# A change to a kernel

A Trainium2 kernel in raw Bass. Each change is traced through the code before it is run; then its result is given, and at the end why.

## The inputs

The reference program's inputs, by name, type and shape:

~~~text
x: float32 [1250, 1024]
src: int32 [21250]
dst: int32 [21250]
edge_weight: float32 [21250]
L0_gnn_bias: float32 [1024]
L0_ffn_router_w: float32 [8, 1024]
L0_ffn_w1: float32 [8, 512, 1024]
L0_ffn_b1: float32 [8, 512]
L0_ffn_w2: float32 [8, 1024, 512]
L0_ffn_b2: float32 [8, 1024]
~~~

## The kernel

This version passes the check below. Parts that the changes do not touch are left out, as marked.

~~~python
from contextlib import ExitStack
import concourse.bass as bass
from concourse import mybir
ALU = mybir.AluOpType
ACT = mybir.ActivationFunctionType
AX = mybir.AxisListType
F32 = mybir.dt.float32
F16 = mybir.dt.float16
I32 = mybir.dt.int32
U32 = mybir.dt.uint32
P = 128
N = 1250
D = 1024
KB = D // P
NE = 21250
E = 8
F = 512
FB = F // P
HALF = 512
EPS = 1e-5
SCALE = 64.0
TILES = (N + P - 1) // P
LAST = N - P
REPEAT = P * TILES - N
WIN = 64
WINS = D // WIN
GRP = 4
LEAST = 3
CHUNKS = (NE + P - 1) // P
NCH = 172
FAR = 2 ** 20
BIG = 512.0
CAP = N // P * P + 2 * P
DUMP = E * CAP
TILES_MAX = (2 * N + E * (P - 1)) // P
TMAX = 32
UNITS = 8
RING = UNITS // 2
MAGIC = 0x5F3759DF
H_ID, H_TRI, H_ONE, H_ONE2, H_IOTA, H_END = 0, 128, 256, 384, 512, 512 + D
S_ID, S_I64, S_I16, S_I8, S_CH, S_EB, S_MASK, S_DUMP, S_IT, S_SC, S_END = (
    0, 128, 192, 208, 216, 220, 228, 238, 258, 290, 291)
class Chain:
    def __init__(self, eng, sem, per):
        self.eng, self.sem, self.per, self.base, self.n = eng, sem, per, 0, 0
    def start(self, index):
        assert self.n in (0, self.per), (self.n, self.per)
        self.base, self.n = index * self.per, 0
    def inc(self, ins):
        self.n += 1
        ins.then_inc(self.sem, 1)
    def link(self, ins):
        self.inc(ins)
        self.eng.wait_ge(self.sem, self.base + self.n)
    def link_apart(self, ins, passed):
        self.link(ins)
        self.eng.sem_inc(passed, 1)
def build_program(nc, x, src, dst, edge_w, bias, router, w1u, w2u, b1, b2, c16, c32, ci, cl, out):
    ctx = ExitStack()
    with ctx:
        def sb(name, shape, dt):
            return ctx.enter_context(nc.sbuf_tensor(name, shape, dt))
        def sem(name):
            return ctx.enter_context(nc.semaphore(name))
        lists = nc.dram_tensor("lists", [DUMP + 4 * P, 4], I32).ap()
        rows = nc.dram_tensor("rows", [N, D], I32).ap()
        acc = nc.dram_tensor("acc", [N + P, D], F32).ap()
        k16 = sb("k16", [P, H_END], F16)
        k32 = sb("k32", [P, S_END], F32)
        kdest = sb("kdest", [P, 4 * TILES], I32)
        slots = sb("slots", [P, 2, 2, UNITS, D], F16)
        wT = slots[:, 1]
        dst1h = slots[:, 0].rearrange("p a b c -> p (a b c)")[:, 0:NCH * WIN].rearrange("p (c n) -> p c n", n=WIN)
        late = sb("late", [P, NCH * 2 * WIN], F16)
        stat = late[:].rearrange("p (c n) -> p c n", n=2 * WIN)
        BCOLS = E * (F + D)
        brow = late[:, 0:BCOLS]
        xs = late[:, BCOLS:BCOLS + 2 * D]
        staging = sb("staging", [P, UNITS, D], F32)
        rows16 = staging[:, RING:UNITS, :].rearrange("p r n -> p (r n)").bitcast(F16).rearrange(
            "p (a h n) -> p a h n", a=2, h=2)
        ring1h = sb("ring1h", [P, 2 * GRP, D], F16)
        x1 = ring1h[:].rearrange("p r n -> p (r n)").bitcast(F32)[:, 0:2 * D].rearrange("p (r n) -> p r n", n=D)
        spare = ring1h[:, GRP:2 * GRP, :].rearrange("p r n -> p (r n)").bitcast(F32)
        quant = spare[:, 0:8 * P].rearrange("p (h q n) -> p h q n", h=2, q=4)
        b12 = spare[0:12, 0:D].bitcast(F16).rearrange("p (a n) -> p a n", a=2)
        tt = spare[0:1, D:D + 2 * TMAX * E].rearrange("p (a i e) -> p a i e", a=2, e=E)
        xin = sb("xin", [P, 2, D], F32)
        xb = sb("xb", [P, 2, D], F32)
# ... lines 90 to 95 left out
        wsum = xln2[:]
        row1 = rows16[:, 0]
        row2 = rows16[:, 1]
        xTs = sb("xTs", [P, 3, 2, KB, P], F16)
        xT = xTs[:, 0:2]
        x2T = xTs[:, 2]
        srcw_flat = xTs[:].rearrange("p a b c d -> p (a b c d)").bitcast(F32)[:, 0:WINS * NCH]
# ... lines 103 to 121 left out
        brow12 = row2[0:12, 0, :].bitcast(F32)
        rw = sb("rw", [P, KB, E], F32)
        rws = sb("rws", [P, KB, 2 * E], F16)
        bn6 = sb("bn6", [P, 2, 2, 6], F32)
        mv = sb("mv", [P, 2, 2], F32)
# ... lines 127 to 148 left out
        ents = sb("ents", [P, 8, 4], I32)
        gidx = sb("gidx", [P, 1], I32)
        dest_i = sb("dest_i", [P, 1], I32)
        psA = ctx.enter_context(nc.psum_tensor("psA", [P, 2, HALF], F32))
        psT = ctx.enter_context(nc.psum_tensor("psT", [P, 2, KB, P], F16))
        psW = ctx.enter_context(nc.psum_tensor("psW", [P, 4, HALF], F32))
        psG = (psA[:].rearrange("p a n -> p (a n)"), psW[:, 2:4, :].rearrange("p a n -> p (a n)"))
        psR = psW[:, 0]
        psK = psW[:, 1]
        psH = psW[:, 2]
        psHT = psW[:, 3].bitcast(F16).rearrange("p (s f n) -> p s f n", s=2, f=FB)
        s = {}
        for name in """k32_in consts_in edges_in biases_in brow_in bcast_in pads_set brow_zero quant_done edges_turned
                       parts_done dst1h_done wtab_done range_turned range_done range_row stat_hi_done stat_lo_done
                       win_merged dve_passed pool_passed act_passed brought wsplit_done xln_done hi1_done lo1_done xb_done t1_done t1_copied
                       gnn_done x1_done stats_done xln2_done hi2_done lo2_done t2_done t2_copied router_done
                       nb_done exp_done gate_done mask_done rank_done slot_done count_done table_done rws_done
                       lists_set b12_lo mcum_zero wsplit_hi gidx_done
                       lo_done hi_done ents_in xs_in xs_done l1_done gelu_done hhi_done hlo_done ht_done ht_copied l2_done
                       y_done dest_done y_added out_done
                       xsT_copied c_edge c_rng c_ln c_rt c_rk c_tab c_row""".split():
            s[name] = sem(name)
        S = s
        src1h_ready = [sem(f"src1h_ready{g}") for g in range(GRP)]
        src1h_used = [sem(f"src1h_used{g}") for g in range(GRP)]
        x_in = [sem(f"x_in{h}") for h in range(2)]
        x1_out = [sem(f"x1_out{h}") for h in range(2)]
        row_out = [sem(f"row_out{h}") for h in range(2)]
        listed = [sem(f"listed{h}") for h in range(2)]
        unit_in = [sem(f"unit_in{r}") for r in range(UNITS)]
        ident = k16[:, H_ID:H_ID + P]
        tri = k16[:, H_TRI:H_TRI + P]
        ones = k16[:, H_ONE:H_ONE + P]
        ones2 = k16[:, H_ONE2:H_ONE2 + P]
        iota1 = k16[:, H_IOTA:H_IOTA + D]
        scale_col = k32[:, S_SC:S_SC + 1]
        ident32 = k32[:, S_ID:S_ID + P]
        def tile_start(t):
            return P * t - REPEAT * (t // (TILES - 1))
        def tiles(body, eng):
            body(0, 0)
            body(1, 1)
            with eng.Fori(1, TILES // 2 - 1) as i:
                body(2 * i, 0)
                body(2 * i + 1, 1)
            for t in range(TILES - 2, TILES + 2):
                body(t, t % 2)
        def within(v, low, high):
            return v if isinstance(v, int) else v.with_bounds(min_val=low, max_val=high)
        def known(t, low):
            return t >= low if isinstance(t, int) else True
        def below(t, high):
            return t < high if isinstance(t, int) else True
        def stats_for(eng, w, stat_group):
            both = eng.value_load(wpack[0:1, 1, bass.ds(w, 1)], min_val=0, max_val=2 ** 12)
            begin, end = within(both >> 6, 0, NCH // GRP), within(both & 63, 0, NCH // GRP)
            with eng.If(end > begin):
                with eng.Fori(begin, end) as g:
                    stat_group(within(g, 0, NCH // GRP - 1))
        def window_range(eng, w):
            v = eng.value_load(wpack[0:1, 0, bass.ds(w, 1)], min_val=2, max_val=2 ** 24)
            return (within((v >> 6) & 255, 0, NCH - LEAST * GRP), within(v & 63, LEAST, NCH // GRP),
                    within(v >> 14, 0, WINS * NCH // GRP))
        block = ctx.enter_context(nc.Block())
        @block.sync
        def _(sp):
            full = NE // P - P
            rest = NE - (P + full) * P
            sp.dma_start(k32[:], c32).then_inc(S["k32_in"], 16)
            for j, a in enumerate((src, dst)):
                sp.dma_start(edge_i[:, 0, j, :], a[0:P * P].rearrange("(c e) -> c e", e=P)).then_inc(S["edges_in"], 16)
            sp.dma_start(edge_f[:, 0, :], edge_w[0:P * P].rearrange("(c e) -> c e", e=P)).then_inc(S["edges_in"], 16)
            sp.wait_ge(S["pads_set"], 1)
            for j, a in enumerate((src, dst)):
                sp.dma_start(edge_i[0:full, 1, j, :],
                             a[P * P:(P + full) * P].rearrange("(c e) -> c e", e=P)).then_inc(S["edges_in"], 16)
                sp.dma_start(edge_i[full:full + 1, 1, j, 0:rest],
                             a[(P + full) * P:NE].rearrange("(c e) -> c e", c=1)).then_inc(S["edges_in"], 16)
            sp.dma_start(edge_f[0:full, 1, :],
                         edge_w[P * P:(P + full) * P].rearrange("(c e) -> c e", e=P)).then_inc(S["edges_in"], 16)
            sp.dma_start(edge_f[full:full + 1, 1, 0:rest],
                         edge_w[(P + full) * P:NE].rearrange("(c e) -> c e", c=1)).then_inc(S["edges_in"], 16)
            sp.dma_start(k16[:], c16).then_inc(S["consts_in"], 16)
            sp.dma_start(kdest[:], ci).then_inc(S["consts_in"], 16)
            sp.dma_start(rw[:], router).then_inc(S["biases_in"], 16)
            sp.dma_start(brow12[0:4, :], b1).then_inc(S["biases_in"], 16)
            sp.dma_start(brow12[4:12, :], b2).then_inc(S["biases_in"], 16)
            for r in range(RING):
                sp.dma_start(staging[:, r, :], w1u[r, :, :]).then_inc(unit_in[r], 16)
            sp.dma_start(lists, cl).then_inc(S["lists_set"], 16)
            def load_x(t):
                sp.wait_ge(S["xb_done"], t - 1)
                sp.wait_ge(S["xln_done"], t - 1)
                sp.dma_start(xin[:, t % 2, :], x[bass.ds(tile_start(t), P), :]).then_inc(x_in[t % 2], 16)
            def load_unit(e, u, place):
                w = w1u if u < 4 else w2u
                sp.dma_start(staging[:, place, :], w[bass.ds(4 * e + u % 4, 1), :, :].rearrange("a p n -> (a p) n")
                             ).then_inc(unit_in[place], 16)
            load_x(2)
            for t in range(TILES + 1):
# ... lines 249 to 255 left out
                if u == TILES - 1:
                    sp.wait_ge(x1_out[1 - u % 2], 16 * (TILES // 2))
                    sp.wait_ge(row_out[1 - u % 2], 16 * (TILES // 2))
                if u >= 0:
                    sp.wait_ge(S["x1_done"], u + 1)
                    sp.dma_start(acc[bass.ds(tile_start(u), P), :], x1[:, u % 2, :]).then_inc(x1_out[u % 2], 16)
                if t + 3 < TILES:
                    load_x(t + 3)
                if u >= 0:
                    sp.wait_ge(S["lo2_done"], u + 1)
                    sp.dma_start(rows[bass.ds(tile_start(u), P), :], row2[:, u % 2, :].bitcast(I32)
                                 ).then_inc(row_out[u % 2], 16)
            sp.wait_ge(S["brow_zero"], 1)
            sp.wait_ge(S["b12_lo"], 1)
            for j in range(2):
                sp.dma_start(brow[32 * j:32 * j + 1, :].rearrange("o (r n) -> o r n", n=D), b12[:, j, :]
                             ).then_inc(S["brow_in"], 16)
            sp.wait_ge(S["t2_done"], TILES)
            for h in range(2):
                sp.wait_ge(row_out[h], 16 * (TILES // 2))
            sp.wait_ge(S["xs_in"], 16)
            for u in range(RING, UNITS):
                load_unit(1, u, u)
            with sp.Fori(2, E) as e:
                for u in range(UNITS):
                    sp.wait_ge(S["lo_done"], UNITS * (e - 1) + u + 1)
                    load_unit(e, u, u)
            tiles_used = sp.value_load(fmisc[0:1, 1, E - 1:E], min_val=E, max_val=TILES_MAX)
# ... lines 284 to 287 left out
        def _(pool):
            pool.memset(edge_i[:, 1], FAR)
            pool.memset(edge_f[:, 1, :], 0.0).then_inc(S["pads_set"], 1)
            pool.memset(ent[:], 0).then_inc(S["mcum_zero"], 1)
            pool.memset(mcum[:, 0, :], 0.0).then_inc(S["mcum_zero"], 1)
            def stat_group(g):
                shape = [P, GRP, WIN]
                pool.tensor_tensor(stat[:, bass.ds(GRP * g, GRP), WIN:2 * WIN], dst1h[:, bass.ds(GRP * g, GRP), :],
                                   whl[:, 1, bass.ds(GRP * g, GRP)].unsqueeze(2).to_broadcast(shape), ALU.mult
                                   ).then_inc(S["stat_lo_done"], GRP)
            def merge(j):
                pool.wait_ge(S["brought"], 2 * j + 2)
                if not isinstance(j, int) or j > 0:
                    pool.wait_ge(S["wsplit_done"], j)
                pool.tensor_tensor(wsum, whigh, wlow, ALU.add).then_inc(S["win_merged"], 1)
            def split_low(j):
                pool.wait_ge(S["wsplit_hi"], j + 1)
                hi = wT[:, 0, bass.ds(j, 1), :].rearrange("p a n -> p (a n)")
                lo = wT[:, 1, bass.ds(j, 1), :].rearrange("p a n -> p (a n)")
                pool.tensor_tensor(lo, wsum, hi, ALU.subtract).then_inc(S["wsplit_done"], 1)
            def low1(t, h):
                pool.wait_ge(S["hi1_done"], t + 1)
                pool.tensor_tensor(row1[:, h, D:2 * D], xln[:], row1[:, h, 0:D], ALU.subtract
                                   ).then_inc(S["lo1_done"], 1)
            def bias_sum(t, h):
                pool.wait_ge(x_in[h], 16 * (t // 2 + 1))
                if known(t, 2):
                    pool.wait_ge(S["x1_done"], t - 1)
                pool.tensor_tensor(xb[:, h, :], xin[:, h, :], biasb[:], ALU.add).then_inc(S["xb_done"], 1)
            pool.wait_ge(S["bcast_in"], 16)
            bias_sum(0, 0)
            low1(0, 0)
# ... lines 320 to 333 left out
                split_low(j)
            def scatter(t, h):
                pool.wait_ge(S["slot_done"], t + 1)
                pool.wait_ge(S["gate_done"], t + 1)
                pool.sem_inc(S["pool_passed"], 1)
                for c in range(2):
                    pool.indirect_dma_start(
                        lists, bass.IndirectOffsetOnAxis(ap=slot_i[:, h, c:c + 1], axis=0), ent[:, h, c, :], None
                    ).then_inc(listed[h], 16)
            def gnn_tile(t, h):
                if below(t, TILES - 1):
                    bias_sum(t + 1, 1 - h)
                if isinstance(t, int) and t == 1:
                    pool.wait_ge(S["gnn_done"], 1)
                    pool.memset(brow, 0.0).then_inc(S["brow_zero"], 1)
                if known(t, 1) and below(t, TILES + 1):
                    low2(t - 1, 1 - h)
                if below(t, TILES - 2):
                    low1(t + 2, h)
                if known(t, 2):
                    scatter(t - 2, h)
            def low2(t, h):
                pool.wait_ge(S["hi2_done"], t + 1)
                pool.tensor_tensor(row2[:, h, D:2 * D], xln2[:], row2[:, h, 0:D], ALU.subtract
                                   ).then_inc(S["lo2_done"], 1)
            pool.wait_ge(S["lists_set"], 16)
            tiles(gnn_tile, pool)
            def gather(i):
                pool.wait_ge(S["ents_in"], 16 * (i + 1))
                if not (isinstance(i, int) and i == 0):
                    pool.wait_ge(S["xs_done"], i)
                    pool.wait_ge(S["xs_in"], 16 * i)
                pool.tensor_copy(gidx[:], ents[:, bass.ds(i & 7, 1), 0:1].rearrange("p a n -> p (a n)")
                                 ).then_inc(S["gidx_done"], 1)
                pool.wait_ge(S["gidx_done"], i + 1)
                pool.sem_inc(S["pool_passed"], 1)
                pool.indirect_dma_start(xs.bitcast(I32), None, rows, bass.IndirectOffsetOnAxis(ap=gidx[:, 0:1], axis=0)
                                        ).then_inc(S["xs_in"], 16)
            for h in range(2):
# ... lines 373 to 380 left out
            def add_rows(i):
                pool.wait_ge(S["y_added"], 16 * i)
                pool.tensor_copy(dest_i[:], ents[:, bass.ds(i & 7, 1), 1:2].rearrange("p a n -> p (a n)")
                                 ).then_inc(S["dest_done"], 1)
                pool.wait_ge(S["dest_done"], i + 1)
                pool.wait_ge(S["y_done"], i + 1)
                pool.sem_inc(S["pool_passed"], 1)
                pool.indirect_dma_start(acc, bass.IndirectOffsetOnAxis(ap=dest_i[:, 0:1], axis=0), yout, None,
                                        compute_op=ALU.add).then_inc(S["y_added"], 16)
# ... lines 390 to 394 left out
        def _(act):
            def norm1(t, h, scales):
                if known(t, 1):
                    act.wait_ge(S["lo1_done"], t)
                act.activation(xln[:], xin[:, h, :], ACT.Identity, bias=scales[:, 1:2], scale=scales[:, 0:1]
                               ).then_inc(S["xln_done"], 1)
                act.wait_ge(S["xln_done"], t + 1)
                if known(t, 2):
                    act.wait_ge(S["t1_done"], t - 1)
                act.copy(row1[:, h, 0:D], xln[:]).then_inc(S["hi1_done"], 1)
            for h in range(2):
                act.dma_start(xin[:, h, :], x[h * P:(h + 1) * P, :]).then_inc(x_in[h], 16)
            act.dma_start(biasb[:], bias.to_broadcast([P, D])).then_inc(S["bcast_in"], 16)
            act.wait_ge(S["stats_done"], 1)
            norm1(0, 0, ab0[:, 0])
# ... lines 410 to 413 left out
            def stat_group(g):
                one4, to4 = dst1h[:, bass.ds(GRP * g, GRP), :], stat[:, bass.ds(GRP * g, GRP), :]
                w4 = whl[:, 0, bass.ds(GRP * g, GRP)]
                for k in range(GRP):
                    ins = act.activation(to4[:, k, 0:WIN], one4[:, k, :], ACT.Copy, scale=w4[:, k:k + 1])
                ins.then_inc(S["stat_hi_done"], GRP)
            def bring(w, h):
                _, groups, before = window_range(act, w)
                act.wait_ge(src1h_used[GRP - 1], before + groups + 2)
                if h == 0 and not (isinstance(w, int) and w == 0):
                    act.wait_ge(S["win_merged"], w // 2)
                here = slice(WIN * h, WIN * h + WIN)
                act.copy(whigh[here], psW[0:WIN, 2 * h:2 * h + 2, :].rearrange("p a n -> p (a n)"))
                act.copy(wlow[here], psW[WIN:2 * WIN, 2 * h:2 * h + 2, :].rearrange("p a n -> p (a n)")
                         ).then_inc(S["brought"], 1)
            def split_high(j):
                act.wait_ge(S["win_merged"], j + 1)
                act.copy(wT[:, 0, bass.ds(j, 1), :].rearrange("p a n -> p (a n)"), wsum).then_inc(S["wsplit_hi"], 1)
# ... lines 432 to 446 left out
            def norm2(t, h, scales):
                if known(t, 1):
                    act.wait_ge(S["lo2_done"], t)
                act.activation(xln2[:], x1[:, h, :], ACT.Identity, bias=scales[:, 1:2], scale=scales[:, 0:1]
                               ).then_inc(S["xln2_done"], 1)
                act.wait_ge(S["xln2_done"], t + 1)
                if known(t, 2):
                    act.wait_ge(row_out[h], 16 * (t // 2))
                act.copy(row2[:, h, 0:D], xln2[:]).then_inc(S["hi2_done"], 1)
            def copy_t2(t):
                act.wait_ge(S["t2_done"], t + 1)
                if known(t, 1):
                    act.wait_ge(S["router_done"], t)
                act.copy(x2T, psT[:]).then_inc(S["t2_copied"], 1)
            def gnn_tile(t, h):
                if known(t, 2) and below(t, TILES):
                    high_unit(t - 2)
                if known(t, 2):
                    copy_t2(t - 2)
                if below(t, TILES + 1):
                    act.wait_ge(S["stats_done"], t + 2)
                if known(t, 1) and below(t, TILES + 1):
                    norm2(t - 1, 1 - h, ab[:, h, :, 1])
                if known(t, 2):
                    act.wait_ge(S["nb_done"], t - 1)
                    if known(t, 3):
                        act.wait_ge(S["gate_done"], t - 2)
                    act.activation(ex[:], m8[:, 1:2], ACT.Exp, bias=nb[:], scale=1.0 / SCALE).then_inc(S["exp_done"], 1)
                if below(t, TILES - 2):
                    norm1(t + 2, h, ab[:, h, :, 0])
            def high_unit(u):
                r = u % RING
                act.wait_ge(unit_in[r], 16 * (u // RING + 1))
                act.activation(slots[:, 0, 0, u, :], staging[:, r, :], ACT.Copy, scale=SCALE).then_inc(S["hi_done"], 1)
# ... lines 481 to 484 left out
            def load_entries(i):
                row = 0 if isinstance(i, int) and i == 0 else act.value_load(
                    ftab[0:1, 1, i:i + 1] if isinstance(i, int) else ftab[0:1, 1, bass.ds(i, 1)], min_val=0,
                    max_val=DUMP + 3 * P)
                if not (isinstance(i, int) and i == 0):
                    act.wait_ge(S["ents_in"], 16 * i)
                act.dma_start(ents[:, bass.ds(i & 7, 1), :].rearrange("p a n -> p (a n)"), lists[bass.ds(row, P), :]
                              ).then_inc(S["ents_in"], 16)
# ... lines 493 to 497 left out
            def gelu(i):
                act.wait_ge(S["l1_done"], i + 1)
                act.activation(hgelu, psH, ACT.Gelu, scale=1.0 / SCALE).then_inc(S["gelu_done"], 1)
                act.wait_ge(S["gelu_done"], i + 1)
                act.copy(hsplit[:, 0, :], hgelu).then_inc(S["hhi_done"], 1)
            def gated(i):
                act.wait_ge(S["l2_done"], i + 1)
                if not (isinstance(i, int) and i == 0):
                    act.wait_ge(S["y_added"], 16 * i)
                act.activation(yout, psA[:].rearrange("p a n -> p (a n)"), ACT.Copy,
                               scale=ents[:, bass.ds(i & 7, 1), 2:3].rearrange("p a n -> p (a n)").bitcast(F32)
                               ).then_inc(S["y_done"], 1)
            def next_weights(i, units):
                fresh = act.value_load(ftab[0:1, 2, bass.ds(i, 1)], min_val=0, max_val=1)
                e = act.value_load(ftab[0:1, 0, bass.ds(i, 1)], min_val=0, max_val=E - 1)
                with act.If(fresh * (E - 1 - e) > 0):
                    for u in units:
                        act.wait_ge(unit_in[u], 16 * e + (48 if u < RING else 16))
                        to = slots[:, bass.ds((e + 1) & 1, 1), 0, u, :].rearrange("p a n -> p (a n)")
                        act.activation(to, staging[:, u, :], ACT.Copy, scale=SCALE).then_inc(S["hi_done"], 1)
# ... lines 518 to 528 left out
        def _(dve):
# ... lines 530 to 535 left out
            def bn(src_tile, kind):
                for b in range(2):
                    c_ln.inc(dve.bn_stats(bn6[:, kind, b, :], src_tile[:, b * HALF:(b + 1) * HALF]))
# ... lines 539 to 564 left out
            L = c_edge.link
            dve.wait_ge(S["edges_in"], 16 * 9)
            dve.wait_ge(S["k32_in"], 16)
            c_edge.start(0)
            L(dve.tensor_scalar(tmp_i, edge_i[:, :, 1, :], 6, None, ALU.arith_shift_right))
# ... lines 570 to 573 left out
            L(dve.tensor_scalar(quant[:, :, 3, :], edge_f, SCALE, None, ALU.mult))
            dve.engine_nop().then_inc(S["quant_done"], 1)
            R = c_rng.link
            c_rng.start(0)
# ... lines 578 to 587 left out
            dve.engine_nop().then_inc(S["range_done"], 1)
            dve.wait_ge(S["edges_turned"], 1)
            L(dve.tensor_copy(eT, psA[:].rearrange("p a n -> p (a n)").rearrange("p (q n) -> p q n", q=4)))
            L(dve.tensor_copy(whi16[:], eT[:, 3, :]))
# ... lines 592 to 598 left out
            filled = [0]
            def R(ins):
                c_rng.inc(ins)
                w = filled[0]
                if w < WINS:
                    c_edge.inc(dve.scalar_tensor_tensor(srcw[:, w, :], eT[:, 0, 0:NCH], float(w), eT[:, 2, 0:NCH],
                                                        ALU.is_equal, ALU.mult))
                    filled[0] += 1
                dve.wait_ge(S["c_rng"], c_rng.base + c_rng.n)
            dve.wait_ge(S["range_turned"], 1)
            R(dve.tensor_reduce(lohiT[:], psT[0:2 * WINS, 0].rearrange("p a n -> p (a n)").bitcast(F32)[:, 0:P], AX.X, ALU.max))
            dve.engine_nop().then_inc(S["range_row"], 1)
            dve.wait_ge(S["range_turned"], 2)
            R(dve.tensor_copy(wrow[:, 0:2, :].rearrange("p a w -> p (a w)"),
                              psT[0:1, 1].rearrange("p a n -> p (a n)").bitcast(F32)[:, 0:2 * WINS]))
            R(dve.scalar_tensor_tensor(wrow[:, 2, :], wrow[:, 0, :], -1.0, wrow[:, 1, :], ALU.mult, ALU.min))
            R(dve.tensor_scalar(wrow[:, 2, :], wrow[:, 2, :], float(NCH - LEAST * GRP), None, ALU.min))
# ... lines 616 to 637 left out
            dve.wait_ge(S["c_edge"], c_edge.base + c_edge.n)
            dve.wait_ge(S["consts_in"], 32)
            def onehots(g, w, c):
                hot4 = ring1h[:, bass.ds(GRP * (g & 1), GRP), :]
                src4 = srcw_flat[:, bass.ds(w * NCH + c, GRP)]
                for k in range(GRP):
                    dve.wait_ge(src1h_used[k], g + 1)
                    dve.tensor_scalar(hot4[:, k, :], iota1, src4[:, k:k + 1], None, ALU.is_equal
                                      ).then_inc(src1h_ready[k], 1)
            def window(w):
                first, groups, before = window_range(dve, w)
                for j in range(LEAST):
                    onehots(before + j, w, within(first + GRP * j, 0, NCH - GRP))
                with dve.If(groups > LEAST):
                    with dve.Fori(LEAST, groups) as j:
                        onehots(before + j, w, within(first + GRP * j, 0, NCH - GRP))
            with dve.Fori(0, WINS // 2) as i:
                window(2 * i)
                window(2 * i + 1)
            dve.wait_ge(S["brought"], WINS)
            dve.wait_ge(S["biases_in"], 48)
            c_tab.start(0)
            T_ = c_tab.link
            T_(dve.tensor_scalar(rws[:, :, 0:E], rw[:], SCALE, None, ALU.mult))
            T_(dve.scalar_tensor_tensor(rws[:, :, E:2 * E], rw[:], SCALE, rws[:, :, 0:E], ALU.mult, ALU.subtract))
            T_(dve.tensor_scalar(b12[:, 0, :], brow12[:], SCALE, None, ALU.mult))
            T_(dve.scalar_tensor_tensor(b12[:, 1, :], brow12[:], SCALE, b12[:, 0, :], ALU.mult, ALU.subtract))
            dve.engine_nop().then_inc(S["rws_done"], 1)
            dve.engine_nop().then_inc(S["b12_lo"], 1)
            def copy_t1(t, h):
                dve.wait_ge(S["t1_done"], t + 1)
                if known(t, 2):
                    dve.wait_ge(S["gnn_done"], t - 1)
                dve.tensor_copy(xT[:, h], psT[:]).then_inc(S["t1_copied"], 1)
            def rank_slots(t, h):
                dve.wait_ge(S["rank_done"], t + 1)
                if known(t, 2):
                    dve.wait_ge(listed[h], 32 * (t // 2))
                c_rk.start(t)
                c_rk.link(dve.tensor_tensor(pos[:, 0, :], psK[:, 0:E], k32[:, S_EB:S_EB + E], ALU.add))
                c_rk.inc(dve.tensor_tensor(pos[:, 1, :], pos[:, 0, :], pick[:, 0, :], ALU.mult))
                c_rk.link(dve.tensor_tensor(pos[:, 2, :], pos[:, 0, :], pick[:, 1, :], ALU.mult))
                c_rk.link(dve.tensor_reduce(slotf[:], pos[:, 1:3, :], AX.X, ALU.add))
                dve.tensor_tensor(slot_i[:, h, :], slotf[:], dump_cols(t), ALU.add).then_inc(S["slot_done"], 1)
            def dump_cols(t):
                return k32[:, bass.ds(2 * t + S_DUMP, 2)]
            def mask_col(t):
                return k32[:, bass.ds(t + S_MASK, 1)]
            def entry_cols(t):
                return kdest[:, bass.ds(4 * t, 4)].rearrange("p (c a) -> p c a", a=2)
            def route(t, h):
                dve.wait_ge(S["router_done"], t + 1)
                c_rt.start(t)
                K = c_rt.link
# ... lines 692 to 712 left out
            def low_unit(t):
                dve.wait_ge(S["hi_done"], t - 1)
                u = t - 2
                hi = slots[:, 0, 0, bass.ds(u, 1), :].rearrange("p a n -> p (a n)")
                lo = slots[:, 0, 1, bass.ds(u, 1), :].rearrange("p a n -> p (a n)")
                st = staging[:, bass.ds(u % RING, 1), :].rearrange("p a n -> p (a n)")
                dve.scalar_tensor_tensor(lo, st, SCALE, hi, ALU.mult, ALU.subtract).then_inc(S["lo_done"], 1)
            def residual(t, h):
                dve.wait_ge(S["gnn_done"], t + 1)
                dve.wait_ge(S["xb_done"], t + 1)
                if known(t, 2):
                    dve.wait_ge(x1_out[h], 16 * (t // 2))
                    dve.wait_ge(S["xln2_done"], t - 1)
                dve.scalar_tensor_tensor(x1[:, h, :], psG[h], 1.0 / SCALE, xb[:, h, :],
                                         ALU.mult, ALU.add).then_inc(S["x1_done"], 1)
            def gnn_tile(t, h):
                one, two = below(t, TILES - 2), known(t, 1) and below(t, TILES + 1)
                if two:
                    residual(t - 1, 1 - h)
                if one or two:
                    c_ln.start(t + 1)
                if one:
                    dve.wait_ge(x_in[h], 16 * (t // 2 + 2))
                    bn(xin[:, h, :], 0)
                if two:
                    dve.wait_ge(S["x1_done"], t)
                    bn(x1[:, 1 - h, :], 1)
                if known(t, 2):
                    dve.wait_ge(S["xln_done"], t if below(t, TILES) and not isinstance(t, int) else min(t, TILES))
                    dve.wait_ge(S["xln2_done"], t - 2 if below(t, TILES + 2) and not isinstance(t, int) else t - 2)
                if one or two:
                    first = 0 if one else 1
                    kinds = 2 if one and two else 1
                    scales(first, kinds, ab[:, h, 0, first:first + kinds], ab[:, h, 1, first:first + kinds])
                if known(t, 2) and below(t, TILES):
                    low_unit(t)
                if known(t, 2):
                    route(t - 2, h)
                if below(t, TILES - 1):
                    copy_t1(t + 1, 1 - h)
                if known(t, 2):
                    rank_slots(t - 2, h)
            dve.wait_ge(S["mcum_zero"], 2)
            copy_t1(0, 0)
            tiles(gnn_tile, dve)
            dve.wait_ge(S["count_done"], 1)
            T_(dve.tensor_copy(cnts[:, 0, :], psR[0:1, 0:E]))
            T_(dve.tensor_scalar(cnts[:, 1, :], cnts[:, 0, :], float(P - 1), None, ALU.add))
            T_(dve.tensor_copy(cnti[:, 0, :], cnts[:, 1, :]))
            T_(dve.tensor_scalar(cnti[:, 0, :], cnti[:, 0, :], 7, None, ALU.arith_shift_right))
            T_(dve.tensor_scalar(cnts[:, 2, :], cnti[:, 0, :], 1.0, None, ALU.max))
            T_(dve.memset(cnts[:, 3, :], 1.0))
            T_(dve.tensor_tensor_scan(cnts[:, 4, :], cnts[:, 3, :], cnts[:, 2, :], 0.0, ALU.mult, ALU.add))
            T_(dve.tensor_copy(fmisc[:, 1, :], cnts[:, 4, :]))
            T_(dve.tensor_scalar(fmisc[:, 2, :], cnts[:, 4, :], -1.0, None, ALU.add))
            T_(dve.tensor_tensor(fmisc[:, 0, :], cnts[:, 0, :], k32[0:1, S_EB:S_EB + E], ALU.add))
# ... lines 769 to 782 left out
            def copy_rows(i):
                dve.wait_ge(S["xs_done"], i + 1)
                dve.tensor_copy(xsT, psT[:]).then_inc(S["xsT_copied"], 1)
            def split_h(i):
                dve.wait_ge(S["hhi_done"], i + 1)
                dve.tensor_tensor(hsplit[:, 1, :], hgelu, hsplit[:, 0, :], ALU.subtract).then_inc(S["hlo_done"], 1)
            def copy_h(i):
                dve.wait_ge(S["ht_done"], i + 1)
                dve.tensor_copy(hT[:, :, 0:FB, :], psHT).then_inc(S["ht_copied"], 1)
# ... lines 792 to 795 left out
            def next_weights(i, units):
                fresh = dve.value_load(ftab[0:1, 2, bass.ds(i, 1)], min_val=0, max_val=1)
                e = dve.value_load(ftab[0:1, 0, bass.ds(i, 1)], min_val=0, max_val=E - 1)
                with dve.If(fresh * (E - 1 - e) > 0):
                    for u in units:
                        dve.wait_ge(S["hi_done"], UNITS * (e + 1) + u + 1)
                        base = slots[:, bass.ds((e + 1) & 1, 1), :, u, :].rearrange("p a s n -> p (a s) n")
                        dve.scalar_tensor_tensor(base[:, 1, :], staging[:, u, :], SCALE, base[:, 0, :],
                                                 ALU.mult, ALU.subtract).then_inc(S["lo_done"], 1)
# ... lines 805 to 811 left out
        def _(pe):
            pe.wait_ge(S["quant_done"], 1)
            turned = psA[:].rearrange("p a n -> p (a n)").rearrange("p (q h n) -> p q h n", q=4, h=2)
            for q in range(4):
                for h in range(2):
                    ins = pe.transpose(turned[:, q, h, :], quant[:, h, q, :], ident32)
            ins.then_inc(S["edges_turned"], 1)
            pe.wait_ge(S["range_done"], 1)
            pe.transpose(psT[0:2 * WINS, 0].rearrange("p a n -> p (a n)").bitcast(F32)[:, 0:P], lohi[:], ident32
                         ).then_inc(S["range_turned"], 1)
            pe.wait_ge(S["range_row"], 1)
            pe.transpose(psT[0:1, 1].rearrange("p a n -> p (a n)").bitcast(F32)[:, 0:2 * WINS], lohiT[:],
                         ident32[0:2 * WINS, 0:2 * WINS]).then_inc(S["range_turned"], 1)
            for k in range(GRP):
                pe.sem_inc(src1h_used[k], 2)
            pe.wait_ge(S["wtab_done"], 1)
            def group(g, c, h, start):
                st4 = stat[:, bass.ds(c, GRP), :]
                hot4 = ring1h[:, bass.ds(GRP * (g & 1), GRP), :]
                pe.wait_ge(S["stat_hi_done"], c + GRP)
                pe.wait_ge(S["stat_lo_done"], c + GRP)
                for k in range(GRP):
                    pe.wait_ge(src1h_ready[k], g + 1)
                    st, hot = st4[:, k, :], hot4[:, k, :]
                    for b in range(2):
                        ins = pe.matmul(psW[:, 2 * h + b, :], st, hot[:, b * HALF:(b + 1) * HALF],
                                        start=(start and k == 0), stop=False, skip_group_check=True)
                    ins.then_inc(src1h_used[k], 1)
            def window(w, h):
                first, groups, before = window_range(pe, w)
                if not isinstance(w, int):
                    pe.wait_ge(S["brought"], w - 1)
                for j in range(LEAST):
                    group(before + j, within(first + GRP * j, 0, NCH - GRP), h, j == 0)
                with pe.If(groups > LEAST):
                    with pe.Fori(LEAST, groups) as j:
                        group(before + j, within(first + GRP * j, 0, NCH - GRP), h, False)
            window(0, 0)
            window(1, 1)
            with pe.Fori(1, WINS // 2) as i:
                window(2 * i, 0)
                window(2 * i + 1, 1)
            def turn(rows, out_t, done):
                for part in range(2):
                    for k in range(KB):
                        ins = pe.transpose(out_t[:, part, k, :], rows[:, part * D + k * P:part * D + (k + 1) * P], ident)
                ins.then_inc(done, 1)
            def turn1(t, h):
                pe.wait_ge(S["lo1_done"], t + 1)
                if known(t, 1):
                    pe.wait_ge(S["t1_copied"], t)
                if known(t, 3):
                    pe.wait_ge(S["t2_copied"], t - 2)
                turn(row1[:, h, :], psT, S["t1_done"])
            def rank(t, h):
                pe.wait_ge(S["mask_done"], t + 1)
                if known(t, 1):
                    pe.wait_ge(S["slot_done"], t)
                pe.matmul(psK[:, 0:E], tri, mk[:, 0, :], start=True, stop=False)
                pe.matmul(psK[:, 0:E], ones, mcum[:, h, :], start=False, stop=True).then_inc(S["rank_done"], 1)
            def turn2(t, h):
                pe.wait_ge(S["lo2_done"], t + 1)
                pe.wait_ge(S["t1_copied"], t + 3 if below(t, TILES - 2) and not isinstance(t, int) else min(t + 3, TILES))
                if known(t, 1):
                    pe.wait_ge(S["t2_copied"], t)
                turn(row2[:, h, :], psT, S["t2_done"])
            def router_mm(t):
                pe.wait_ge(S["t2_copied"], t + 1)
                if known(t, 1):
                    pe.wait_ge(S["mask_done"], t)
                for part in range(2):
                    for k in range(KB):
                        ins = pe.matmul(psR[:, 0:2 * E], x2T[:, part, k, :], rws[:, k, :],
                                        start=(part == 0 and k == 0), stop=(part == 1 and k == KB - 1))
                ins.then_inc(S["router_done"], 1)
            def products(t, h, blocks):
                for k in blocks:
                    for part, wpart in ((0, 0), (0, 1), (1, 0)):
                        for b in range(2):
                            ins = pe.matmul(psG[h][:, b * HALF:(b + 1) * HALF], xT[:, h, part, k, :],
                                            wT[:, wpart, k, b * HALF:(b + 1) * HALF],
                                            start=(k == 0 and part == 0 and wpart == 0), stop=(k == KB - 1 and part == 1))
                if blocks[-1] == KB - 1:
                    ins.then_inc(S["gnn_done"], 1)
            def gnn_tile(t, h):
                now = below(t, TILES)
                if now:
                    pe.wait_ge(S["t1_copied"], t + 1)
                    if known(t, 2):
                        pe.wait_ge(S["x1_done"], t - 1)
                    products(t, h, (0, 1))
                if known(t, 2):
                    turn2(t - 2, h)
                if now:
                    products(t, h, (2, 3))
                if known(t, 2):
                    router_mm(t - 2)
                if below(t, TILES - 1):
                    turn1(t + 1, 1 - h)
                if now:
                    products(t, h, (4, 5))
                if known(t, 2):
                    rank(t - 2, h)
                if now:
                    products(t, h, (6, 7))
            pe.wait_ge(S["wsplit_done"], WINS // 2)
            pe.wait_ge(S["rws_done"], 1)
            turn1(0, 0)
            tiles(gnn_tile, pe)
            pe.wait_ge(S["mask_done"], TILES)
            pe.matmul(psR[:, 0:E], ones, mcum[:, 0, :], start=True, stop=True).then_inc(S["count_done"], 1)
            pe.wait_ge(S["table_done"], 1)
            pe.wait_ge(S["brow_in"], 32)
            last = pe.value_load(fmisc[0:1, 2, E - 1:E], min_val=E - 1, max_val=TILES_MAX - 1)
            def turn_rows(i):
                pe.wait_ge(S["xs_in"], 16 * (i + 1))
                if not (isinstance(i, int) and i == 0):
                    pe.wait_ge(S["xsT_copied"], i)
                turn(xs, psT, S["xs_done"])
            def layer1(i, e):
                pe.wait_ge(S["xsT_copied"], i + 1)
                if not (isinstance(i, int) and i == 0):
                    pe.wait_ge(S["gelu_done"], i)
                pe.wait_ge(S["lo_done"], UNITS * e + RING)
                slot = slots[:, bass.ds(e & 1, 1)].rearrange("p o a b n -> p (o a) b n")
                pe.matmul(psH, ones2, brow[:, bass.ds(e * F, F)], start=True, stop=False)
                for k in range(KB):
                    cols = slice((k % 2) * F, (k % 2) * F + F)
                    for part, wpart in ((0, 0), (0, 1), (1, 0)):
                        ins = pe.matmul(psH, xsT[:, part, k, :], slot[:, wpart, k // 2, cols],
                                        start=False, stop=(k == KB - 1 and part == 1))
                ins.then_inc(S["l1_done"], 1)
            def turn_h(i):
                pe.wait_ge(S["hlo_done"], i + 1)
                if not (isinstance(i, int) and i == 0):
                    pe.wait_ge(S["ht_copied"], i)
                for part in range(2):
                    for f in range(FB):
                        ins = pe.transpose(psHT[:, part, f, :], hsplit[:, part, f * P:(f + 1) * P], ident)
                ins.then_inc(S["ht_done"], 1)
            def layer2(i, e):
                pe.wait_ge(S["ht_copied"], i + 1)
                if not (isinstance(i, int) and i == 0):
                    pe.wait_ge(S["y_done"], i)
                pe.wait_ge(S["lo_done"], UNITS * e + UNITS)
                slot = slots[:, bass.ds(e & 1, 1)].rearrange("p o a b n -> p (o a) b n")
                for b in range(2):
                    pe.matmul(psA[:, b, :], ones2, brow[:, bass.ds(E * F + e * D + b * HALF, HALF)], start=True, stop=False)
                for f in range(FB):
                    for part, wpart in ((0, 0), (0, 1), (1, 0)):
                        for b in range(2):
                            ins = pe.matmul(psA[:, b, :], hT[:, part, f, :], slot[:, wpart, 4 + f, b * HALF:(b + 1) * HALF],
                                            start=False, stop=(f == FB - 1 and part == 1))
                ins.then_inc(S["l2_done"], 1)
            turn_rows(0)
            layer1(0, 0)
# ... lines 968 to 971 left out
                e1 = pe.value_load(ftab[0:1, 0, bass.ds(i + 1, 1)], min_val=0, max_val=E - 1)
                layer1(i + 1, e1)
                turn_rows(i + 2)
                layer2(i, e0)
                turn_h(i + 1)
            layer2(last, E - 1)
def constants(np):
    p = np.arange(P)
    k16 = np.zeros((P, H_END), np.float16)
    k16[:, H_ID:H_ID + P] = np.eye(P)
    k16[:, H_TRI:H_TRI + P] = p[:, None] < p[None, :]
    k16[:, H_ONE:H_ONE + P] = 1
    k16[0, H_ONE2:H_ONE2 + P] = 1
    k16[32, H_ONE2:H_ONE2 + P] = 1
    k16[:, H_IOTA:H_IOTA + D] = np.arange(1, D + 1)
    k32 = np.zeros((P, S_END), np.float32)
    k32[:, S_ID:S_ID + P] = np.eye(P)
    k32[:, S_I64:S_I64 + WIN] = np.arange(WIN)
    k32[:, S_I16:S_I16 + WINS] = np.arange(WINS)
    k32[:, S_I8:S_I8 + E] = np.arange(E)
    for h in range(2):
        k32[:, S_CH + h] = BIG - (p + P * h)
        k32[:, S_CH + 2 + h] = p + P * h + 1
    k32[:, S_EB:S_EB + E] = np.arange(E) * CAP
    k32[:, S_MASK:S_MASK + TILES] = 1
    k32[:REPEAT, S_MASK + TILES - 1] = 0
# ... lines 998 to 1006 left out
    pads[:, 1] = N + np.arange(DUMP + 4 * P) % P
    return k16, k32, kd, pads
def kernel(x, src, dst, edge_weight, L0_gnn_bias, L0_ffn_router_w, L0_ffn_w1, L0_ffn_b1, L0_ffn_w2, L0_ffn_b2):
    import numpy as np
    import concourse.bacc as bacc
    from concourse.bass_utils import run_bass_kernel_spmd
    def lay(a):
        return np.ascontiguousarray(a)
    k16, k32, kd, pads = constants(np)
    w1 = np.asarray(L0_ffn_w1).transpose(0, 2, 1).reshape(E, UNITS // 2, 2, P, F).transpose(0, 1, 3, 2, 4)
    w2 = np.asarray(L0_ffn_w2).transpose(0, 2, 1)
    arrays = {
        "x": lay(x), "src": lay(src), "dst": lay(dst), "edge_w": lay(edge_weight),
        "bias": lay(np.asarray(L0_gnn_bias).reshape(1, D)),
        "router": lay(np.asarray(L0_ffn_router_w).reshape(E, KB, P).transpose(2, 1, 0)),
        "w1u": lay(w1.reshape(E * UNITS // 2, P, 2 * F)), "w2u": lay(w2.reshape(E * FB, P, D)),
        "b1": lay(np.asarray(L0_ffn_b1).reshape(E * F // D, D)), "b2": lay(L0_ffn_b2),
        "c16": k16, "c32": k32, "ci": kd, "cl": pads,
    }
    nc = bacc.Bacc("TRN2", target_bir_lowering=False, num_devices=1)
    args = {name: nc.dram_tensor(name, a.shape, mybir.dt.from_np(a.dtype), kind="ExternalInput").ap()
            for name, a in arrays.items()}
    out = nc.dram_tensor("out", (N, D), F32, kind="ExternalOutput").ap()
# ... lines 1030 to 1033 left out
~~~

## The check

Each version is built for the chip and then run in the instruction-level simulator with its race detector on. The run must end, and the outputs must be finite and agree with the reference within bounds. A version can fail by a data race, a semaphore race, a deadlock, NaN or inf, wrong values, a read of memory that it has not written, or a refusal by the build. The simulator fills memory that was never written with NaN and refuses most reads of bytes that still belong to an earlier tile.

## Change 1, to the kernel above

~~~diff
--- before.py
+++ after.py
@@ -37,7 +37,7 @@
 UNITS = 8
 RING = UNITS // 2
 MAGIC = 0x5F3759DF
-H_ID, H_TRI, H_ONE, H_ONE2, H_IOTA, H_END = 0, 128, 256, 384, 512, 512 + D
+H_ID, H_TRI, H_ONE, H_IOTA, H_END = 0, 128, 256, 384, 384 + D
 S_ID, S_I64, S_I16, S_I8, S_CH, S_EB, S_MASK, S_DUMP, S_IT, S_SC, S_END = (
     0, 128, 192, 208, 216, 220, 228, 238, 258, 290, 291)
 class Chain:
@@ -74,7 +74,7 @@
         late = sb("late", [P, NCH * 2 * WIN], F16)
         stat = late[:].rearrange("p (c n) -> p c n", n=2 * WIN)
         BCOLS = E * (F + D)
-        brow = late[:, 0:BCOLS]
+        brow = late[0:2, 0:BCOLS]
         xs = late[:, BCOLS:BCOLS + 2 * D]
         staging = sb("staging", [P, UNITS, D], F32)
         rows16 = staging[:, RING:UNITS, :].rearrange("p r n -> p (r n)").bitcast(F16).rearrange(
@@ -158,7 +158,7 @@
         psH = psW[:, 2]
         psHT = psW[:, 3].bitcast(F16).rearrange("p (s f n) -> p s f n", s=2, f=FB)
         s = {}
-        for name in """k32_in consts_in edges_in biases_in brow_in bcast_in pads_set brow_zero quant_done edges_turned
+        for name in """k32_in consts_in edges_in biases_in brow_in bcast_in pads_set quant_done edges_turned
                        parts_done dst1h_done wtab_done range_turned range_done range_row stat_hi_done stat_lo_done
                        win_merged dve_passed pool_passed act_passed brought wsplit_done xln_done hi1_done lo1_done xb_done t1_done t1_copied
                        gnn_done x1_done stats_done xln2_done hi2_done lo2_done t2_done t2_copied router_done
@@ -179,7 +179,7 @@
         ident = k16[:, H_ID:H_ID + P]
         tri = k16[:, H_TRI:H_TRI + P]
         ones = k16[:, H_ONE:H_ONE + P]
-        ones2 = k16[:, H_ONE2:H_ONE2 + P]
+        ones2 = k16[0:2, H_ONE:H_ONE + P]
         iota1 = k16[:, H_IOTA:H_IOTA + D]
         scale_col = k32[:, S_SC:S_SC + 1]
         ident32 = k32[:, S_ID:S_ID + P]
@@ -265,10 +265,10 @@
                     sp.wait_ge(S["lo2_done"], u + 1)
                     sp.dma_start(rows[bass.ds(tile_start(u), P), :], row2[:, u % 2, :].bitcast(I32)
                                  ).then_inc(row_out[u % 2], 16)
-            sp.wait_ge(S["brow_zero"], 1)
+            sp.wait_ge(S["gnn_done"], 1)
             sp.wait_ge(S["b12_lo"], 1)
             for j in range(2):
-                sp.dma_start(brow[32 * j:32 * j + 1, :].rearrange("o (r n) -> o r n", n=D), b12[:, j, :]
+                sp.dma_start(brow[j:j + 1, :].rearrange("o (r n) -> o r n", n=D), b12[:, j, :]
                              ).then_inc(S["brow_in"], 16)
             sp.wait_ge(S["t2_done"], TILES)
             for h in range(2):
@@ -343,9 +343,6 @@
             def gnn_tile(t, h):
                 if below(t, TILES - 1):
                     bias_sum(t + 1, 1 - h)
-                if isinstance(t, int) and t == 1:
-                    pool.wait_ge(S["gnn_done"], 1)
-                    pool.memset(brow, 0.0).then_inc(S["brow_zero"], 1)
                 if known(t, 1) and below(t, TILES + 1):
                     low2(t - 1, 1 - h)
                 if below(t, TILES - 2):
@@ -654,6 +651,12 @@
             with dve.Fori(0, WINS // 2) as i:
                 window(2 * i)
                 window(2 * i + 1)
+            def copy_t1(t, h):
+                dve.wait_ge(S["t1_done"], t + 1)
+                if known(t, 2):
+                    dve.wait_ge(S["gnn_done"], t - 1)
+                dve.tensor_copy(xT[:, h], psT[:]).then_inc(S["t1_copied"], 1)
+            copy_t1(0, 0)
             dve.wait_ge(S["brought"], WINS)
             dve.wait_ge(S["biases_in"], 48)
             c_tab.start(0)
@@ -664,11 +667,6 @@
             T_(dve.scalar_tensor_tensor(b12[:, 1, :], brow12[:], SCALE, b12[:, 0, :], ALU.mult, ALU.subtract))
             dve.engine_nop().then_inc(S["rws_done"], 1)
             dve.engine_nop().then_inc(S["b12_lo"], 1)
-            def copy_t1(t, h):
-                dve.wait_ge(S["t1_done"], t + 1)
-                if known(t, 2):
-                    dve.wait_ge(S["gnn_done"], t - 1)
-                dve.tensor_copy(xT[:, h], psT[:]).then_inc(S["t1_copied"], 1)
             def rank_slots(t, h):
                 dve.wait_ge(S["rank_done"], t + 1)
                 if known(t, 2):
@@ -753,7 +751,6 @@
                 if known(t, 2):
                     rank_slots(t - 2, h)
             dve.wait_ge(S["mcum_zero"], 2)
-            copy_t1(0, 0)
             tiles(gnn_tile, dve)
             dve.wait_ge(S["count_done"], 1)
             T_(dve.tensor_copy(cnts[:, 0, :], psR[0:1, 0:E]))
@@ -825,6 +822,18 @@
             for k in range(GRP):
                 pe.sem_inc(src1h_used[k], 2)
             pe.wait_ge(S["wtab_done"], 1)
+            def turn(rows, out_t, done):
+                for part in range(2):
+                    for k in range(KB):
+                        ins = pe.transpose(out_t[:, part, k, :], rows[:, part * D + k * P:part * D + (k + 1) * P], ident)
+                ins.then_inc(done, 1)
+            def turn1(t, h):
+                pe.wait_ge(S["lo1_done"], t + 1)
+                if known(t, 1):
+                    pe.wait_ge(S["t1_copied"], t)
+                if known(t, 3):
+                    pe.wait_ge(S["t2_copied"], t - 2)
+                turn(row1[:, h, :], psT, S["t1_done"])
             def group(g, c, h, start):
                 st4 = stat[:, bass.ds(c, GRP), :]
                 hot4 = ring1h[:, bass.ds(GRP * (g & 1), GRP), :]
@@ -846,23 +855,13 @@
                 with pe.If(groups > LEAST):
                     with pe.Fori(LEAST, groups) as j:
                         group(before + j, within(first + GRP * j, 0, NCH - GRP), h, False)
+            pe.wait_ge(S["consts_in"], 32)
+            turn1(0, 0)
             window(0, 0)
             window(1, 1)
             with pe.Fori(1, WINS // 2) as i:
                 window(2 * i, 0)
                 window(2 * i + 1, 1)
-            def turn(rows, out_t, done):
-                for part in range(2):
-                    for k in range(KB):
-                        ins = pe.transpose(out_t[:, part, k, :], rows[:, part * D + k * P:part * D + (k + 1) * P], ident)
-                ins.then_inc(done, 1)
-            def turn1(t, h):
-                pe.wait_ge(S["lo1_done"], t + 1)
-                if known(t, 1):
-                    pe.wait_ge(S["t1_copied"], t)
-                if known(t, 3):
-                    pe.wait_ge(S["t2_copied"], t - 2)
-                turn(row1[:, h, :], psT, S["t1_done"])
             def rank(t, h):
                 pe.wait_ge(S["mask_done"], t + 1)
                 if known(t, 1):
@@ -912,11 +911,12 @@
                     products(t, h, (4, 5))
                 if known(t, 2):
                     rank(t - 2, h)
+                if isinstance(t, int) and t == 0:
+                    pe.wait_ge(S["wsplit_done"], WINS // 2)
+                    pe.wait_ge(S["rws_done"], 1)
                 if now:
                     products(t, h, (6, 7))
-            pe.wait_ge(S["wsplit_done"], WINS // 2)
-            pe.wait_ge(S["rws_done"], 1)
-            turn1(0, 0)
+            pe.wait_ge(S["wsplit_done"], WINS // 2 - 1)
             tiles(gnn_tile, pe)
             pe.wait_ge(S["mask_done"], TILES)
             pe.matmul(psR[:, 0:E], ones, mcum[:, 0, :], start=True, stop=True).then_inc(S["count_done"], 1)
@@ -981,8 +981,6 @@
     k16[:, H_ID:H_ID + P] = np.eye(P)
     k16[:, H_TRI:H_TRI + P] = p[:, None] < p[None, :]
     k16[:, H_ONE:H_ONE + P] = 1
-    k16[0, H_ONE2:H_ONE2 + P] = 1
-    k16[32, H_ONE2:H_ONE2 + P] = 1
     k16[:, H_IOTA:H_IOTA + D] = np.arange(1, D + 1)
     k32 = np.zeros((P, S_END), np.float32)
     k32[:, S_ID:S_ID + P] = np.eye(P)
~~~

### Trace

1. The diff, in order.
   - H_ONE2 goes, H_IOTA becomes 384 and H_END becomes 384 + D.
   - `brow` shrinks to partitions 0:2 of `late`.
   - `brow_zero` goes.
   - `ones2` becomes rows 0:2 of the H_ONE block.
   - SP waits `gnn_done` 1 instead of `brow_zero`, and the brow DMAs land on partitions 0 and 1 instead of 0 and 32.
   - Pool loses its wait on `gnn_done` and its memset at t = 1.
   - DVE runs `copy_t1(0, 0)` right after the windows, before `brought`. It touches psT, xT[:, 0] and `t1_copied`.
   - PE gets `consts_in` 32 and `turn1(0, 0)` before `window(0, 0)`. This touches psT, row1[:, 0] and `t1_done`.
   - PE waits `wsplit_done` 7 before the tiles, then 8 and `rws_done` inside tile 0 before blocks (6, 7).
   - `constants` drops two rows.

2. Constants. k16 now has 384 + 1024 = 1408 columns. `k16 = sb("k16", [P, H_END], F16)` and the host array share H_END. iota1 reads columns 384 to 1407, and `constants` writes 1 to 1024 there. H_ONE is columns 256 to 383, all ones on every row, so ones2 is ones on rows 0 and 1. No printed line still uses H_ONE2.

3. Bias matmul. Is a two-row contraction right? `pe.matmul(psH, ones2, brow[:, ...])` has K = 2 and starts at partition 0 on both operands; the output keeps M = 128 and N = 512, one bank. It gives brow[0] + brow[1], the high and low halves. Formerly rows 0 and 32 carried the halves and the zeros elsewhere were needed. Now no row outside 0:2 is read. E*(F + D) = 12288 columns, and each DMA brings 12 rows of 1024 from `b12[:, j, :]`, so both rows are filled completely. PE waits `brow_in` 32, the total of both DMAs. No stale byte reaches psH or psA.

4. Can the brow DMA overwrite live `stat`? brow covers chunks 0 to 95 of stat. PE increments `gnn_done` to 1 on the last product of tile 0, after every window matmul. The Trainium skill's TensorE page says matmuls complete in program order. PE's tile 0 also follows wsplit_done 8, which follows `brought`, and ACT and Pool made their stats earlier. b12 is complete at `b12_lo`. The new SP wait carries what brow_zero carried, without the memset.

5. Waits lost with the Pool block. After it, Pool at t = 1 runs `low2(0, 0)`, waiting `hi2_done` 1. ACT's norm2(0) waits `stats_done` 3, which needs DVE's bn on x1, after residual(0) waited `gnn_done` 1. `bias_sum(2, 0)` waits `x1_done` 1, itself behind gnn_done 1. `low1(3, 1)` waits hi1_done 4, behind t1_done 2. No Pool access printed there leaned on the removed wait alone.

6. PE's early turn1(0, 0). Who wrote ident? The k16 and kdest DMAs add 16 each to `consts_in`, so 32 means both landed. row1[:, 0]: high half by ACT norm1(0, 0), low half by Pool low1(0, 0), and PE waits `lo1_done` 1. known(0, 1) is false, so nothing else is waited for.

7. Does that wait close a cycle? low1(0, 0) needs hi1_done 1, and ACT's norm1(0, 0) needs stats_done 1 and x_in. Both calls are printed ahead of the definitions of ACT's and Pool's stat groups. Does DVE give stats_done before it blocks on windows? The line of that increment is left out. But ACT already waited for it ahead of its stat groups, and PE's windows need `stat_hi_done`, so it cannot depend on PE's windows. SP's k16 DMA sits behind pads_set only, the first Pool work. No cycle.

8. psT before the windows. psT is 2*8*128*2 = 4096 bytes, two banks. Its earlier users are the range transposes into psT[0:32, 0] and psT[0:1, 1], read by DVE into lohiT and wrow. PE waits `wtab_done`; its increment is on a left-out line. The table is derived from wrow, whose `R` copies each wait for completion, so those reads precede it. PE writes psT after that wait. Windows then write psW, four other banks, while DVE reads psT: no shared bank for the two engines.

9. DVE's early copy writes xT[:, 0], bytes 0 to 4095 of xTs, where `srcw_flat` also lives (16*172*4 = 11008 bytes). Are the one-hot reads finished? Formerly `brought` 16 implied all of them. Now t1_done 1 is met early and proves nothing. Bytes below 4096 are elements 0 to 1023; window 5 begins at 860, window 6 at 1032. Windows 6 to 15 add at least 30 groups, and each group g waits `src1h_used[k]` at g + 1. With the initial 2, that means PE consumed group g - 2, and PE consumes only after `src1h_ready`, incremented on DVE completion. So the reads of windows 0 to 5 are complete long before the copy. The last window reads from byte 10320 up, disjoint.

10. Other readers of xT[:, 0]: PE's products only, behind t1_copied 1. The later T_ chain writes rws and b12. b12 lies in ring1h slots 4 to 7 and is still behind `brought` 16, hence after PE's hot reads.

11. wsplit_done 7. Pool's split_low(j) increments once per j, so 7 means j = 0 to 6 done; each low split waits wsplit_hi j + 1, so the high halves are too. Tile 0 reads k = 0, 1, then 2, 3, then 4, 5, at most needing 6. Split 7 writes only unit 7 of wT. Blocks (6, 7) follow wsplit_done 8. The final value is 8, with Pool the only printed incrementer.

12. Is PSUM free for tile 0 that early? psG[0] is psA, last read by DVE's eT copy before the windows; wtab_done orders that. psW banks 2 and 3 may still be read by ACT's `bring` of window 15, but tile 0 does not write them. Tile 1 uses them as psG[1], after wsplit_done 8, which implies brought 16.

13. turn1(1, 1) in tile 0 waits lo1_done 2 and t1_copied 1. DVE gives the latter right after its windows. Pool's low1(1, 1) falls in partly omitted lines, but this call's position is unchanged against tiles. Could PE block before giving something split 7 needs? `brought` 16 needs src1h_used from PE, already issued, so no. DVE's rws work needs brought and biases_in 48, neither tied to tile 0. copy_t1(1, 1) comes after it and waits t1_done 2, which PE reaches before waiting rws_done.

14. Early t1_done and row1 reuse. norm1(2, 0) waits t1_done 1 before overwriting row1[:, 0]. That is incremented on the last transpose, so the overwrite follows all reads. t1_copied counts stay 1, 2, ... with one copy per tile, only the first moved.

15. Left-out lines (constants, kernel, route, scales, some views) are not judged. The riskiest new access is DVE's write of xT[:, 0] over srcw. It is closed by `dve.wait_ge(src1h_used[k], g + 1)` across the last ten windows. The reduced wsplit wait is closed by the inner wait before (6, 7). No fault was found, so the forecast is a pass.

Verdict before the run: it passes the check (chance of passing: 87 in 100).

### Result

The version passed the check.

## Why change 1 passed

A near version failed with a data race:

~~~text
RaceCondition: Single-core race (core 0)
READ(k16) without proper synchronization with prior op WRITE(k16) that updates consts_in to 16, but this READ only waited on consts_in >= 0. The prior op is SDMA packets on HWDGE queue of SP (qSPDynamicHW) engines 0,1,2,3,4,5,6,7,8,9,10,11,12,13,14,15 (#10 on engine 0).
Prior Instruction I-63 :  SP DMACopy out=[dt.float16@k16_set:[[1536, 128], [1, 1536]]] in=[dt.float16@c16_set:[[1536, 128], [1, 1536]]] queue=qSPDynamicHW mode=Copy oob_is_err=True cce_op=AluOpType.bypass single_packet=False ant_dge_precooked=True  update:S[consts_in]+=16
[cut]
~~~

From that version to this one (the hunks that bear on the fault; 7 others are left out):

~~~diff
--- before.py
+++ after.py
@@ -859,4 +856,5 @@
                     with pe.Fori(LEAST, groups) as j:
                         group(before + j, within(first + GRP * j, 0, NCH - GRP), h, False)
+            pe.wait_ge(S["consts_in"], 32)
             turn1(0, 0)
             window(0, 0)
~~~

The easiest break is the moved `turn1(0, 0)`. It now transposes with `ident`, columns of `k16`, before `window(0, 0)`. Its own wait, `lo1_done`, says nothing about the `k16` DMA. In the kernel before the change PE reached it after `wsplit_done` 8. That rests on `brought`, on PE's matmuls, and through `src1h_ready` on DVE's `dve.wait_ge(S["consts_in"], 32)`. The move cuts that chain, and the added `pe.wait_ge(S["consts_in"], 32)` replaces it. SP's two DMAs on that semaphore, `k16` and `kdest`, add 16 each, so 32 can be met only when both have fully landed. The Trainium skill's DMA page says only the full increment proves the data landed.

The near version had the early `turn1(0, 0)` without this wait. Its message names a READ of `k16` that "only waited on consts_in >= 0", against I-63, the SP DMA that raises it to 16. The reader is not printed; it is likely the first of these PE transposes. The other differing lines (two-row `brow`, `ones2`, the lost memset) do not order that read.

The early `copy_t1(0, 0)` over `srcw_flat` is safe too. It writes 4096 bytes, reaching windows 0 to 5. At least 30 later groups, each gated by `src1h_used`, follow their last reads.

The trace in hindsight. The forecast was right. Step 6 decided it: `consts_in` 32 covers both DMAs before `ident` is read.

Step 4, "PE's tile 0 also follows wsplit_done 8", is false: tile 0 starts after 7, and only blocks (6, 7) wait for 8, as step 11 states. Its conclusion stands, since `gnn_done` comes after those blocks.

Step 7, "Both calls are printed ahead of the definitions of ACT's and Pool's stat groups", is false for Pool: its `def stat_group(g)` stands before `low1(0, 0)`.

Steps 7 and 8 rested on left-out lines for the increments of `stats_done` and `wtab_done`. The pass settles both doubts for the simulator: no deadlock, and no race on psT. Step 15 ranked the `srcw_flat` overwrite above the `k16` read that the near version failed on. A chip run: not run.

To carry over. When an engine's first use of a DMA-loaded constant moves ahead of the work whose waits covered that load indirectly, check that the engine now waits, itself or through a signal from an engine that has waited, for the full count of the load's semaphore, summed over every DMA that can have incremented it by then.
